# A change to a kernel

A Trainium2 kernel in Tile for eight cores. Each change is traced through the code before it is run; then its result is given, and at the end why.

## The inputs

From the reference program:

~~~python
kernel_name = 'mk_xattn_ffn_d1_seqx_r4_236a9b'
~~~

The reference program's inputs, by name, type and shape, before any split over the cores:

~~~text
x: bfloat16 [2, 1024, 256]
ctx_1024: bfloat16 [2, 154, 256]
L0_xattn_Wq: bfloat16 [256, 256]
L0_xattn_Wkv: bfloat16 [256, 512]
L0_xattn_Wout: bfloat16 [256, 256]
L0_xattn_bout: bfloat16 [256]
L0_ffn_Wg: bfloat16 [256, 8]
L0_ffn_W1: bfloat16 [8, 256, 512]
L0_ffn_W2: bfloat16 [8, 512, 256]
~~~

## The kernel

This version passes the check below.

~~~python
import numpy as np
import concourse.bass as bass
from concourse import mybir
from concourse.replica_groups import PhysicalAddress, get_dma_mask_from_physical, logical_to_physical_core_id
BF = mybir.dt.bfloat16
F32 = mybir.dt.float32
F16 = mybir.dt.float16
ALU = mybir.AluOpType
ACTF = mybir.ActivationFunctionType
AX = mybir.AxisListType
RG = [list(range(8))]
def input_shard_spec():
    return {
        "ctx_1024": ("core_a", None, None),
        "L0_xattn_Wq": (None, ("core_b", "hbm")),
    }
def _consts():
    p = np.arange(128)
    f = np.zeros((128, 260), np.float32)
    f[:, 0:128] = np.eye(128)
    for r in range(4):
        f[:, 128 + 32 * r:160 + 32 * r] = np.arange(32) / 32.0 - (0, 1, 33, 1057)[r]
    f[p, 256 + p // 32] = 1.0
    b = np.zeros((128, 565), np.float32)
    tri = BIG * (p[:, None] <= p[None, :])
    b[:, 0:128] = np.eye(128)
    b[:, 128:256] = tri
    b[:, 256:282] = BIG
    b[:, 282:308] = tri[:, 0:26]
    b[:, 308:436] = 1.0
    b[:, 436:564] = -1e30 * (p[:, None] < p[None, :])
    b[16::32, 564] = KROW
    return f, b
NC, NX = 154, 1024
HQ = 512
BIG = 1e38
KROW = 64.0
SAFE = 64.0
OCT = 22
def kernel(tc, ins, outs):
    nc = tc.nc
    import ml_dtypes
    cf, cb = _consts()
    x, ctx = ins["x"], ins["ctx_1024"]
    Wq, Wkv, Wout, bout = ins["L0_xattn_Wq"], ins["L0_xattn_Wkv"], ins["L0_xattn_Wout"], ins["L0_xattn_bout"]
    Wg, W1, W2 = ins["L0_ffn_Wg"], ins["L0_ffn_W1"], ins["L0_ffn_W2"]
    out = outs[0]
    cf_d = nc.inline_tensor(cf, name="cf_d")
    cb_d = nc.inline_tensor(cb.astype(ml_dtypes.bfloat16), name="cb_d")
    ci_d = nc.inline_tensor(np.eye(128).astype(np.float16), name="ci_d")
    PE, ACT, DVE = mybir.EngineType.PE, mybir.EngineType.Activation, mybir.EngineType.DVE
    with tc.sbuf_pool(name="w", bufs=1) as wp, tc.sbuf_pool(name="wk", bufs=2) as wk, \
            tc.psum_pool(name="ps", bufs=1) as pp:
        pid_s = nc.sync.partition_id()
        nc.scalar.preload_act_table_set("natural_log_exp_and_others")
        cbt = wp.tile([128, 565], BF, name="cbt")
        identh = wp.tile([128, 128], F16, name="identh")
        cx = wp.tile([77, 2, 256], BF, name="cx")
        wq0 = wp.tile([128, 2, 64], BF, name="wq0")
        wkv0 = wp.tile([128, 2, 2, 64], BF, name="wkv0")
        xb = wp.tile([128, 8, 256], BF, name="xb")
        nc.scalar.dma_start(out=cx[:], in_=ctx[0].rearrange("(j p) d -> p j d", p=77))
        nc.scalar.dma_start(out=cbt[:], in_=cb_d[:, :])
        nc.scalar.dma_start(out=identh[:], in_=ci_d[:, :])
        nc.scalar.dma_start(out=wq0[:], in_=Wq.rearrange("(c p) n -> p c n", p=128))
        won = wp.tile([128, 2, 256], BF, name="won")
        nc.scalar.dma_start(out=won[:], in_=Wout.rearrange("(c p) n -> p c n", p=128))
        wgb = wp.tile([128, 2, 8], BF, name="wgb")
        nc.scalar.dma_start(out=wgb[:], in_=Wg.rearrange("(c p) n -> p c n", p=128))
        goff = (pid_s % 4) * 64
        for t0, t1 in ((0, 2), (2, 4), (4, 8)):
            nc.sync.dma_start(
                out=xb[:, t0:t1, :],
                in_=x[bass.ds(pid_s // 4, 1), 128 * t0:128 * t1, :].rearrange("o (t p) d -> p (o t) d", p=128))
            if t1 == 4:
                for s_ in range(2):
                    nc.sync.dma_start(out=wkv0[:, :, s_, :],
                                      in_=Wkv[:, bass.ds(goff + 256 * s_, 64)].rearrange("(c p) n -> p c n", p=128))
        ident = cbt[:, 0:128]
        tri = cbt[:, 128:256]
        ones32 = cbt[:, 308:340]
        mask2 = cbt[:, 128:308]
        woT = wp.tile([128, 2, 4, 4, 32], BF, name="woT")
        krow = wp.tile([128, 1], F32, name="krow")
        nc.gpsimd.tensor_copy(krow[:], cbt[:, 564:565])
        wqp = wp.tile([128, 2, 4, 32], F16, name="wqp")
        wkp = wp.tile([128, 2, 4, 32], F16, name="wkp")
        wv = wp.tile([128, 2, 64], F16, name="wv")
        va = wp.tile([128, 10, 4, 32], F16, name="va")
        qz = wp.tile([128, 4, NX], F16, name="qz")
        nc.gpsimd.memset(wqp[:].rearrange("p c h d -> p (c h d)").bitcast(F32), 0.0)
        nc.gpsimd.memset(wkp[:].rearrange("p c h d -> p (c h d)").bitcast(F32), 0.0)
        nc.gpsimd.memset(qz[:].rearrange("p h n -> p (h n)").bitcast(F32)[:, 0:1024], 0.0)
        nc.gpsimd.tensor_copy(wqp[:, :, :, 0:16], wq0[:].rearrange("p c (h d) -> p c h d", h=4))
        nc.gpsimd.tensor_copy(wkp[:, :, :, 0:16], wkv0[:, :, 0, :].rearrange("p c (h d) -> p c h d", h=4))
        nc.gpsimd.tensor_copy(wv[:], wkv0[:, :, 1, :])
        nc.gpsimd.memset(woT[:].rearrange("p c g h d -> p (c g h d)").bitcast(F32), 0.0)
        nc.gpsimd.memset(va[:].rearrange("p c h d -> p (c h d)").bitcast(F32), 0.0)
        nc.gpsimd.memset(qz[:].rearrange("p h n -> p (h n)").bitcast(F32)[:, 1024:2048], 0.0)
        cft = wp.tile([128, 260], F32, name="cft")
        nc.sync.dma_start(out=cft[:], in_=cf_d[:, :])
        identf = cft[:, 0:128]
        wop0 = wp.tile([128, 4, 256], BF, name="wop0")
        wop = wp.tile([128, 4, 264], F16, name="wop")
        nc.gpsimd.memset(wop0[:].rearrange("p g n -> p (g n)").bitcast(F32), 0.0)
        wo_v = Wout.rearrange("(g h d) n -> h d g n", g=4, h=4)
        for h in range(4):
            nc.sync.dma_start(out=wop0[32 * h:32 * h + 16, :, :], in_=wo_v[h])
        bo = wp.tile([128, 256], BF, name="bo")
        nc.sync.dma_start(out=bo[:], in_=bout.rearrange("(o n) -> o n", o=1).broadcast_to([128, 256]))
        xr = wp.tile([128, 2, 256], BF, name="xr")
        for H in range(2):
            for b in range(2):
                nc.sync.dma_start(out=xr[64 * b:64 * b + 64, H, :],
                                  in_=x[b, bass.ds(pid_s * 64 + 512 * H, 64), :])
        w1t = wp.tile([128, 8, 2, 512], BF, name="w1t")
        w2t = wp.tile([128, 8, 4, 256], BF, name="w2t")
        for e in range(0, 8, 2):
            nc.sync.dma_start(out=w1t[:, e:e + 2], in_=W1[e:e + 2].rearrange("e (c p) n -> p e c n", p=128))
        for e in range(0, 8, 2):
            nc.sync.dma_start(out=w2t[:, e:e + 2], in_=W2[e:e + 2].rearrange("e (c p) n -> p e c n", p=128))
        catT = wp.tile([128, 2, NC + NX], F16, name="catT")
        kT = wp.tile([128, 1280], F16, name="kT")
        st = wp.tile([128, 8, 6], F32, name="st")
        mv = wp.tile([128, 8, 2], F32, name="mv")
        rs = wp.tile([128, 8], F32, name="rs")
        xn = wp.tile([128, 8, 256], F16, name="xn")
        epst = wp.tile([128, 1], F32, name="epst")
        xrb = wp.tile([128, 2, 256], F32, name="xrb")
        x1 = wp.tile([128, 2, 256], F32, name="x1")
        xtT = wp.tile([128, 2, 2, 128], BF, name="xtT")
        pr = wp.tile([128, 8, 2], F32, name="pr")
        pf = wp.tile([128, 8, 2], F32, name="pf")
        pwr = wp.tile([128, 8], F32, name="pwr")
        rvo = [wp.tile([128, 7, 256], BF, name=f"rvo{tt}") for tt in range(2)]
        for tt in range(2):
            nc.gpsimd.memset(rvo[tt][:].rearrange("p r d -> p (r d)").bitcast(F32), 0.0)
        nc.gpsimd.memset(pwr[:, 0:8], -0.5)
        ones16 = wp.tile([128, 128], F16, name="ones16")
        wgs = wp.tile([128, 2, 2, 8], F16, name="wgs")
        xrl = wp.tile([128, 2, 8], F32, name="xrl")
        nc.gpsimd.tensor_copy(wop[:, :, 0:256], wop0[:])
        nc.gpsimd.tensor_copy(ones16[:], cbt[:, 308:436])
        for H in range(2):
            nc.gpsimd.tensor_tensor(out=xrb[:, H, :], in0=xr[:, H, :], in1=bo[:], op=ALU.add)
        def coll(o, i, **kw):
            with tc.collective(replica_groups=RG, shared_outs=[o], sems=1) as cc:
                (r,) = cc.sems
                inc = cc.remote_dma_broadcast_einops(o, i, remote_sem=r, **kw)
                cc.wait_inc(r, inc, acquire=[o])
        def mtile(name, shape=(128, 512), dt=F32):
            return pp.tile(list(shape), dt, name=name, tag="m", bufs=2)
        def stats(t):
            nc.vector.bn_stats(out=st[:, t, :], in_=xb[:, t, :])
            nc.vector.bn_aggr(out=mv[:, t, :], in_=st[:, t, :])
        def rstd(sl):
            nc.scalar.activation(out=rs[:, sl], in_=mv[:, sl, 1], func=ACTF.Ln, bias=epst[:])
            nc.scalar.activation(out=rs[:, sl], in_=rs[:, sl], func=ACTF.Exp, scale=-0.5)
        def norm(t):
            nc.vector.tensor_scalar(out=xn[:, t, :], in0=xb[:, t, :], scalar1=mv[:, t, 0:1], scalar2=rs[:, t:t + 1],
                                    op0=ALU.subtract, op1=ALU.mult)
        def trans(t, copy):
            pt = mtile("ptx", (128, 2, 2, 128), F16)
            for u in range(2):
                for kc in range(2):
                    nc.tensor.transpose(out=pt[:, kc, u, :], in_=xn[:, t + u, 128 * kc:128 * kc + 128], identity=identh[:])
            copy(out=catT[:, :, NC + 128 * t:NC + 128 * t + 256].rearrange("p c (u k) -> p c u k", u=2), in_=pt[:])
        def proj(w, c0, n, name):
            ps = mtile(name)
            for kc in range(2):
                nc.tensor.matmul(ps[:, 0:n], lhsT=w[:, kc].rearrange("p h d -> p (h d)"),
                                 rhs=catT[:, kc, c0:c0 + n], start=kc == 0, stop=kc == 1)
            return ps
        def vproj(c0, c1):
            ps = mtile("vps")
            for c in range(c0, c1):
                n = min(128, NC + NX - 128 * c)
                for kc in range(2):
                    nc.tensor.matmul(ps[0:n, 64 * (c - c0):64 * (c - c0) + 64], lhsT=catT[:, kc, 128 * c:128 * c + n],
                                     rhs=wv[:, kc, :], start=kc == 0, stop=kc == 1)
            n = min(128, NC + NX - 128 * (c1 - 1))
            nc.vector.tensor_copy(va[0:n, c0:c1, :, 0:16],
                                  ps[0:n, 0:64 * (c1 - c0)].rearrange("p (t h d) -> p t h d", t=c1 - c0, h=4))
        def vcopy(out, in_):
            nc.vector.tensor_copy(out, in_)
        groups = []
        ORDER = [[0, 3, 1, 4, 2], [0, 1, 6, 2, 7, 3, 8, 5, 4]]
        FULL = [[0, 1], [0, 1, 2]]
        for H in range(2):
            q0 = HQ * H
            last = 4 * H + 4
            for ci, c in enumerate(ORDER[H]):
                off = max(0, 128 * (c - 1) - 26 - q0)
                for hp in range(2):
                    groups.append(dict(H=H, c=c, off=off, hp=hp, extra=c == last, n=HQ - off, stop=ci == len(ORDER[H]) - 1))
        Sps, Pt, acc = {}, {}, {}
        def emit_S(k, s=None):
            g = groups[k]
            if s is None:
                s = pp.tile([128, 2, 512], F32, name="s", tag="s", bufs=2)
            Sps[k] = s
            q0 = HQ * g["H"]
            full = g["c"] in FULL[g["H"]]
            parts = [(g["c"], 0, g["n"])]
            if g["extra"]:
                parts.append((g["c"] + 1, 154, 26))
            for c, p0, n in parts:
                for i in range(2):
                    h = g["hp"] + 2 * i
                    r = slice(0, 128) if full else slice(64 * i, 64 * i + 64)
                    nc.tensor.matmul(s[:, i, p0:p0 + n], lhsT=kT[r, 128 * c:128 * c + 128],
                                     rhs=qz[r, h, q0 + HQ - n:q0 + HQ], start=True, stop=True,
                                     tile_position=None if full else (64 * i, 0))
        def emit_exp(k):
            g = groups[k]
            if g["hp"] == 0 and k not in Pt:
                Pt[k] = wk.tile([128, 4, 512], BF, name="P", tag="P", bufs=5)
            P = Pt[k - g["hp"]]
            n = 180 if g["extra"] else g["n"]
            nc.scalar.activation(out=P[:, g["hp"]:4:2, 0:n], in_=Sps[k][:, :, 0:n], func=ACTF.Exp)
            if g["hp"] == 1:
                d = 128 * (g["c"] - 1) - 26 - HQ * g["H"]
                if g["extra"]:
                    nc.vector.tensor_tensor(out=P[:, :, 0:180], in0=P[:, :, 0:180],
                                            in1=mask2.unsqueeze(1).broadcast_to([128, 4, 180]), op=ALU.min)
                elif d >= 0:
                    nc.vector.tensor_tensor(out=P[:, :, 0:128], in0=P[:, :, 0:128],
                                            in1=tri.unsqueeze(1).broadcast_to([128, 4, 128]), op=ALU.min)
                elif d == -26:
                    nc.vector.tensor_tensor(out=P[:, :, 0:102], in0=P[:, :, 0:102],
                                            in1=tri[:, 26:128].unsqueeze(1).broadcast_to([128, 4, 102]), op=ALU.min)
        pvs, sms = {}, {}
        def emit_pv(k):
            g = groups[k]
            H, c, off = g["H"], g["c"], g["off"]
            P = Pt[k - 1]
            if c == 0 and H not in pvs:
                pvs[H] = pp.tile([128, 512], F32, name="pv", tag="pv", bufs=1)
                sms[H] = pp.tile([128, 512], F32, name="sm", tag="sm", bufs=1)
            parts = [(c, off, 0, HQ - off)]
            if g["extra"]:
                parts.append((c + 1, HQ - 26, 154, 26))
            for cc_, o, p0, n in parts:
                for h in range(4):
                    nc.tensor.matmul(pvs[H][32 * h:32 * h + 32, o:o + n], lhsT=va[:, cc_, h, :],
                                     rhs=P[:, h, p0:p0 + n], start=c == 0, stop=g["stop"], tile_position=(0, 32 * h))
        def emit_sum(k):
            g = groups[k]
            H, c, off = g["H"], g["c"], g["off"]
            P = Pt[k - 1]
            parts = [(off, 0, HQ - off)]
            if g["extra"]:
                parts.append((HQ - 26, 154, 26))
            for o, p0, n in parts:
                for h in range(4):
                    nc.tensor.matmul(sms[H][32 * h:32 * h + 32, o:o + n], lhsT=ones32, rhs=P[:, h, p0:p0 + n],
                                     start=c == 0, stop=g["stop"], tile_position=(0, 32 * h))
        oTs, recs, rvs = {}, {}, {}
        def norm_out(H, cuts):
            oTs[H] = oT = wk.tile([128, 512], F16, name="oT", tag="oT", bufs=2)
            rec = wk.tile([128, 512], F32, name="rec", tag="rec", bufs=2)
            for a, b in cuts:
                nc.scalar.activation(out=rec[:, a:b], in_=sms[H][:, a:b], func=ACTF.Ln)
            for a, b in cuts:
                nc.scalar.activation(out=rec[:, a:b], in_=rec[:, a:b], func=ACTF.Exp, scale=-1.0)
            for a, b in cuts:
                nc.vector.tensor_tensor(out=oT[:, a:b], in0=pvs[H][:, a:b], in1=rec[:, a:b], op=ALU.mult)
        def exchange(H):
            rv = wp.tile([128, 8, 64], F16, name=f"rv{H}")
            rvs[H] = rv
            coll(rv[:], oTs[H][:].rearrange("p (s f) -> p s f", s=8), rearrange="R p S f -> S p R f")
        D = {}
        def router_weights1():
            cs = mtile("cs")
            for kc in range(2):
                nc.tensor.matmul(cs[:, 0:8], lhsT=onesb, rhs=wgb[:, kc, :], start=kc == 0, stop=kc == 1)
            wgc = wp.tile([128, 2, 8], F32, name="wgc")
            for kc in range(2):
                nc.vector.scalar_tensor_tensor(out=wgc[:, kc, :], in0=cs[:, 0:8], scalar=-1.0 / 256, in1=wgb[:, kc, :],
                                               op0=ALU.mult, op1=ALU.add)
            nc.vector.tensor_copy(wgs[:, :, 0, :], wgc[:])
            nc.vector.tensor_tensor(out=wgs[:, :, 1, :], in0=wgc[:], in1=wgs[:, :, 0, :], op=ALU.subtract)
            tp = mtile("wot", (128, 2, 256), BF)
            for kc in range(2):
                for c in range(2):
                    nc.tensor.transpose(out=tp[:, kc, 128 * c:128 * c + 128], in_=won[:, c, 128 * kc:128 * kc + 128], identity=ident)
            nc.vector.tensor_copy(woT[:, :, :, :, 0:16], tp[:].rearrange("p c (g h d) -> p c g h d", g=4, h=4))
        def router_weights2():
            ww = mtile("ww")
            for g in range(4):
                for kc in range(2):
                    nc.tensor.matmul(ww[:, 16 * g:16 * g + 16], lhsT=woT[:, kc, g].rearrange("p h d -> p (h d)"),
                                     rhs=wgs[:, kc].rearrange("p s e -> p (s e)"), start=kc == 0, stop=kc == 1)
            wws = wp.tile([128, 4, 2, 8], F32, name="wws")
            nc.vector.tensor_copy(wws[:], ww[:, 0:64].rearrange("p (g s e) -> p g s e", g=4, s=2))
            nc.vector.tensor_tensor(out=wop[:, :, 256:264], in0=wws[:, :, 0, :], in1=wws[:, :, 1, :], op=ALU.add)
        def router_residual1():
            xrT = wp.tile([128, 3, 2, 128], BF, name="xrT")
            tp = mtile("xrt", (128, 3, 2, 128), BF)
            for j, src in enumerate((xr[:, 0, :], xr[:, 1, :], bo[:])):
                for kc in range(2):
                    nc.tensor.transpose(out=tp[:, j, kc, :], in_=src[:, 128 * kc:128 * kc + 128], identity=ident)
            nc.vector.tensor_copy(xrT[:], tp[:])
            D["xrT"] = xrT
        def router_residual2():
            xrT = D["xrT"]
            lp = mtile("xrl")
            for H in range(2):
                for i, j in enumerate((H, 2)):
                    for kc in range(2):
                        nc.tensor.matmul(lp[:, 16 * H:16 * H + 16], lhsT=xrT[:, j, kc, :], rhs=wgs[:, kc].rearrange("p s e -> p (s e)"),
                                         start=i + kc == 0, stop=i + kc == 2)
            xl = wp.tile([128, 2, 2, 8], F32, name="xl")
            nc.vector.tensor_copy(xl[:], lp[:, 0:32].rearrange("p (h s e) -> p h s e", h=2, s=2))
            nc.vector.tensor_tensor(out=xrl[:], in0=xl[:, :, 0, :], in1=xl[:, :, 1, :], op=ALU.add)
        def post1(H):
            y = mtile("y")
            for g in range(4):
                for b in range(2):
                    nc.tensor.matmul(y[64 * b:64 * b + 64, 0:264], lhsT=rvs[H][:, 4 * b + g, :], rhs=wop[:, g, :],
                                     start=g == 0, stop=g == 3, tile_position=(0, 64 * b))
            nc.vector.tensor_tensor(out=x1[:, H, :], in0=y[:, 0:256], in1=xrb[:, H, :], op=ALU.add)
            st2 = wk.tile([128, 6], F32, name="st2", tag="st2")
            mv2 = wk.tile([128, 2], F32, name="mv2", tag="mv2")
            ve = wk.tile([128, 1], F32, name="ve", tag="ve")
            nc.vector.bn_stats(out=st2[:], in_=x1[:, H, :])
            nc.vector.bn_aggr(out=mv2[:], in_=st2[:])
            nc.vector.tensor_scalar(out=ve[:], in0=mv2[:, 1:2], scalar1=1e-5, scalar2=None, op0=ALU.add)
            rs2 = wk.tile([128, 1], F32, name="rs2", tag="rs2")
            nc.gpsimd.tensor_tensor(out=rs2[:], in0=ve[:], in1=pwr[:, 0:1], op=ALU.pow)
            lg = wk.tile([128, 8], F32, name="lg", tag="lg")
            nc.vector.tensor_tensor(out=lg[:], in0=y[:, 256:264], in1=xrl[:, H, :], op=ALU.add)
            mx = wk.tile([128, 1], F32, name="mx", tag="mx")
            nc.vector.tensor_reduce(out=mx[:], in_=lg[:], op=ALU.max, axis=AX.X)
            nc.vector.tensor_scalar(out=lg[:], in0=lg[:], scalar1=mx[:], scalar2=0.5, op0=ALU.subtract, op1=ALU.mult)
            D["mv2", H], D["lg", H], D["rs2", H] = mv2, lg, rs2
        def post2(H):
            lg, rs2 = D["lg", H], D["rs2", H]
            ex = wk.tile([128, 8], F32, name="ex", tag="ex")
            se = wk.tile([128, 1], F32, name="se", tag="se")
            D["ex", H], D["se", H] = ex, se
            if H == 0:
                nc.scalar.activation(out=lg[:], in_=lg[:], func=ACTF.Exp, scale=rs2[:])
                nc.vector.scalar_tensor_tensor(out=ex[:], in0=lg[:], scalar=1.0, in1=lg[:], op0=ALU.mult, op1=ALU.mult, accum_out=se[:])
                return
            th = wk.tile([128, 8], F32, name="th", tag="th")
            nc.scalar.activation(out=th[:], in_=lg[:], func=ACTF.Tanh, scale=rs2[:])
            dn = wk.tile([128, 8], F32, name="dn", tag="dn")
            nc.vector.tensor_scalar(out=dn[:], in0=th[:], scalar1=-1.0, scalar2=1.0, op0=ALU.mult, op1=ALU.add)
            nc.vector.tensor_scalar(out=th[:], in0=th[:], scalar1=1.0, scalar2=0.0, op0=ALU.add, op1=ALU.max)
            nc.vector.reciprocal(out=dn[:], in_=dn[:])
            nc.vector.scalar_tensor_tensor(out=ex[:], in0=th[:], scalar=1.0, in1=dn[:], op0=ALU.mult, op1=ALU.mult, accum_out=se[:])
        def post3(H):
            ex, se = D["ex", H], D["se", H]
            nc.vector.reciprocal(out=se[:], in_=se[:])
            nc.vector.tensor_scalar(out=pr[:, :, H], in0=ex[:], scalar1=se[:], scalar2=2.0**-OCT, op0=ALU.mult, op1=ALU.max)
            nc.vector.tensor_scalar(out=pf[:, :, H], in0=pr[:, :, H].bitcast(mybir.dt.int32), scalar1=2.0**-23 / (OCT + 1),
                                    scalar2=-(127.0 - OCT) / (OCT + 1), op0=ALU.mult, op1=ALU.add)
        def post3b(H):
            xt = wk.tile([128, 256], BF, name="xt", tag="xt")
            nc.vector.tensor_scalar(out=xt[:], in0=x1[:, H, :], scalar1=D["mv2", H][:, 0:1], scalar2=D["rs2", H][:],
                                    op0=ALU.subtract, op1=ALU.mult)
            D["xt", H] = xt
        def post4(H):
            tps = mtile("tps", (128, 2, 128), BF)
            for kc in range(2):
                nc.tensor.transpose(out=tps[:, kc, :], in_=D["xt", H][:, 128 * kc:128 * kc + 128], identity=ident)
            nc.vector.tensor_copy(xtT[:, :, H, :], tps[:])
        wnat = wp.tile([128, 8, 4, 32], F16, name="wnat")
        nc.gpsimd.memset(wnat[:].rearrange("p t h d -> p (t h d)").bitcast(F32), 0.0)
        am = wp.tile([128, 3], F32, name="am")
        am4 = wp.tile([128, 4], F32, name="am4")
        nmax = wp.tile([128, 8, 4], F32, name="nmax")
        s4 = wp.tile([128, 4], F32, name="s4")
        safe = wp.tile([128, 1], mybir.dt.int32, name="safe")
        def absmax(o, i):
            nc.vector.tensor_reduce(out=o, in_=i, op=ALU.max, axis=AX.X, apply_absolute_value=True)
        def bound1():
            absmax(am4[:, 0:1], qs[:, 0:HQ])
            absmax(am4[:, 2:3], kT[:, 0:NC + HQ])
        def bound1b():
            absmax(am4[:, 3:4], kT[:, NC + HQ:NC + NX])
            absmax(am4[:, 1:2], qs[:, HQ:NX])
            nc.vector.tensor_tensor(out=am[:, 0:2], in0=am4[:, 0:3:2], in1=am4[:, 1:4:2], op=ALU.max)
            nc.vector.tensor_tensor(out=am[:, 2:3], in0=am[:, 0:1], in1=am[:, 1:2], op=ALU.mult)
        def bound2():
            bp = mtile("bp")
            nc.tensor.matmul(bp[0:1, 0:4], lhsT=am[:, 2:3], rhs=cft[:, 256:260], start=True, stop=True)
            nc.vector.tensor_scalar(out=s4[0:1, :], in0=bp[0:1, 0:4], scalar1=SAFE, scalar2=None, op0=ALU.is_le)
            nc.vector.tensor_reduce(out=safe[0:1, :], in_=s4[0:1, :], op=ALU.min, axis=AX.X)
        def guard():
            ok = nc.values_load(safe[0:1, 0:1], engines=[PE, ACT, DVE],
                                skip_runtime_bounds_check_because="the value is only compared with 0")
            with tc.If(ok == 0):
                sa, sb = Sps[12], Sps[11]
                saf, sbf = sa[:].rearrange("p a n -> p (a n)"), sb[:].rearrange("p a n -> p (a n)")
                for t in range(8):
                    for h in range(4):
                        w = 128 * t + 282
                        for c0 in range(0, w, 512):
                            c1 = min(c0 + 512, w)
                            o = saf[:, c0:c1] if c0 < 1024 else sbf[:, 0:c1 - c0]
                            d0, d1 = max(c0, w - 128), c1
                            nc.tensor.matmul(o, lhsT=qz[:, h, 128 * t:128 * t + 128], rhs=kT[:, c0:c1], start=True, stop=d0 >= d1)
                            if d0 < d1:
                                nc.tensor.matmul(o[:, d0 - c0:d1 - c0], lhsT=ident, rhs=cbt[:, 436 + d0 - w + 128:436 + d1 - w + 128],
                                                 start=False, stop=True)
                        nc.vector.tensor_reduce(out=nmax[:, t, h:h + 1], in_=saf[:, 0:min(w, 1024)], op=ALU.max, axis=AX.X)
                        if w > 1024:
                            nc.vector.tensor_reduce(out=am[:, 0:1], in_=sbf[:, 0:w - 1024], op=ALU.max, axis=AX.X)
                            nc.vector.tensor_tensor(out=nmax[:, t, h:h + 1], in0=nmax[:, t, h:h + 1], in1=am[:, 0:1], op=ALU.max)
                nc.vector.tensor_scalar(out=wnat[:, :, :, 16], in0=nmax[:], scalar1=-1.0 / KROW, scalar2=None, op0=ALU.mult)
                for t in range(8):
                    nc.tensor.matmul(saf[:, 128 * t:128 * t + 128], lhsT=wnat[:, t].rearrange("p h d -> p (h d)"), rhs=identh[:],
                                     start=True, stop=True)
                for H in range(2):
                    nc.vector.tensor_tensor(out=qs[:, HQ * H:HQ * H + HQ], in0=qs[:, HQ * H:HQ * H + HQ],
                                            in1=sa[:, H, :], op=ALU.add)
                    q_spread(H)
                for k in range(12):
                    if k < 10:
                        Pt[k] = Pt[8]
                    emit_S(k, (sa, sb)[k % 2])
                    emit_exp(k)
                    if k < 10 and k % 2:
                        emit_pv(k)
                        emit_sum(k)
                emit_S(12, sa)
        onesb = cbt[:, 308:436]
        qs = wp.tile([128, NX], F16, name="qs")
        def q_spread(H):
            for h in range(4):
                r = slice(32 * h, 32 * h + 32)
                nc.vector.tensor_copy(qz[r, h, HQ * H:HQ * H + HQ], qs[r, HQ * H:HQ * H + HQ])
        Y = wp.tile([128, 8, 2, 256], BF, name="Y")
        units = [(ep, H) for H in range(2) for ep in range(4)]
        F, ys = {}, {}
        def ffn1(ui, js=(0, 1)):
            ep, H = units[ui]
            for j in js:
                if j == 0:
                    F[ui] = pp.tile([128, 2, 4, 128], F32, name="hps", tag="s", bufs=2)
                ffn1_mm(F[ui][:, j], ui, j)
        def ffn1_mm(o, ui, j):
            ep, H = units[ui]
            for fc in range(4):
                for kc in range(2):
                    nc.tensor.matmul(o[:, fc, :], lhsT=w1t[:, 2 * ep + j, kc, 128 * fc:128 * fc + 128],
                                     rhs=xtT[:, kc, H, :], start=kc == 0, stop=kc == 1)
        def ffn1_early(ui, j):
            if j == 0:
                F[ui] = wk.tile([128, 2, 4, 128], F16, name="pre", tag="pre", bufs=2)
            o = mtile("hs", (128, 4, 128))
            ffn1_mm(o, ui, j)
            nc.vector.tensor_copy(F[ui][:, j], o[:])
        def ffn_gelu(ui):
            hT = wk.tile([128, 2, 4, 128], BF, name="hT", tag="hT", bufs=8)
            nc.scalar.activation(out=hT[:], in_=F[ui][:], func=ACTF.Gelu)
            F[ui] = hT
        def ffn2(ui, js=(0, 1)):
            ep, H = units[ui]
            for j in js:
                if j == 0:
                    ys[ui] = pp.tile([128, 2, 256], F32, name="yps", tag="pv" if ui == 2 else "m", bufs=1 if ui == 2 else 2)
                for fc in range(4):
                    nc.tensor.matmul(ys[ui][:, j, :], lhsT=F[ui][:, j, fc, :], rhs=w2t[:, 2 * ep + j, fc, :],
                                     start=fc == 0, stop=fc == 3)
        def ffn_keep(ui):
            ep, H = units[ui]
            nc.scalar.copy(out=Y[:, 2 * ep:2 * ep + 2, H, :], in_=ys[ui][:])
        man = tc.manual_schedule(engines={ACT, PE})
        man.__enter__()
        if True:
            nc.vector.memset(epst[:], 1e-5)
            nc.vector.memset(kT[:, NC + NX:1280], 0.0)
            cps = mtile("cps", (128, 2, 2, 128), BF)
            for j in range(2):
                for kc in range(2):
                    nc.tensor.transpose(out=cps[:, kc, j, 0:77], in_=cx[:, j, 128 * kc:128 * kc + 128], identity=ident[0:77, 0:77])
            nc.scalar.copy(out=catT[:, :, 0:NC].rearrange("p c (j k) -> p c j k", j=2), in_=cps[:, :, :, 0:77])
            stats(0)
            stats(1)
            rstd(slice(0, 2))
            stats(2)
            stats(3)
            rstd(slice(2, 4))
            ps = proj(wkp, 0, NC, "kps")
            nc.scalar.activation(out=kT[:, 0:NC], in_=ps[:, 0:NC], func=ACTF.Identity, bias=krow[:])
            norm(0)
            norm(1)
            trans(0, nc.scalar.copy)
            norm(2)
            norm(3)
            trans(2, nc.scalar.copy)
            for t in range(4, 8):
                stats(t)
            rstd(slice(4, 8))
            ps = mtile("qps")
            for j in range(2):
                for kc in range(2):
                    nc.tensor.matmul(ps[:, 256 * j:256 * j + 256], lhsT=wqp[:, kc].rearrange("p h d -> p (h d)"),
                                     rhs=catT[:, kc, NC + 256 * j:NC + 256 * j + 256], start=kc == 0, stop=kc == 1)
            nc.scalar.mul(out=qs[:, 0:HQ], in_=ps[:], mul=0.25)
            ps = proj(wkp, NC, HQ, "kps")
            nc.scalar.activation(out=kT[:, NC:NC + HQ], in_=ps[:], func=ACTF.Identity, bias=krow[:])
            norm(4)
            norm(5)
            q_spread(0)
            emit_S(0)
            emit_S(1)
            vproj(0, 5)
            norm(6)
            norm(7)
            def q_late():
                ps = proj(wqp, NC + HQ, HQ, "qps")
                nc.vector.tensor_scalar(out=qs[:, HQ:2 * HQ], in0=ps[:], scalar1=0.25, scalar2=None, op0=ALU.mult)
                q_spread(1)
            def k_late():
                ps = proj(wkp, NC + HQ, HQ, "kps")
                nc.vector.tensor_scalar(out=kT[:, NC + HQ:NC + 2 * HQ], in0=ps[:], scalar1=krow[:], scalar2=None, op0=ALU.add)
            hooks = {
                0: [lambda: trans(4, vcopy)],
                1: [lambda: trans(6, vcopy)],
                2: [k_late, bound1],
                3: [lambda: vproj(5, 9), lambda: vproj(9, 10)],
                5: [q_late, bound1b],
                11: [lambda: norm_out(0, [(0, 512)]), lambda: exchange(0), router_weights1, router_residual1],
                13: [router_weights2, router_residual2],
                16: [lambda: post1(0)],
                20: [lambda: post2(0), lambda: post3b(0), lambda: post3(0)],
                21: [lambda: post4(0)],
                22: [lambda: ffn1_early(0, 0)],
                23: [lambda: ffn1_early(0, 1)],
                24: [lambda: ffn1_early(1, 0)],
            }
            NG = len(groups)
            pend, pends = [], []
            for k in range(NG):
                emit_exp(k)
                if k == 10:
                    bound2()
                if k == 11:
                    guard()
                if k + 2 < NG:
                    emit_S(k + 2)
                lag = 3 if 10 <= k < 14 else 1
                new = pend and groups[pend[0]]["H"] < groups[k]["H"]
                if pends and pends[0] not in pend and (pends[0] <= k - lag - 1 or new):
                    emit_sum(pends.pop(0))
                while pend and (pend[0] <= k - lag or new):
                    emit_pv(pend.pop(0))
                    if new:
                        while pends:
                            emit_sum(pends.pop(0))
                        new = False
                if groups[k]["hp"] == 1:
                    pend.append(k)
                    pends.append(k)
                for f in hooks.get(k, []):
                    f()
            while pends:
                emit_sum(pends.pop(0))
            while pend:
                emit_pv(pend.pop(0))
            norm_out(1, [(0, 256), (256, 512)])
        exchange(1)
        ffn1(2)
        ffn1_early(1, 1)
        ffn1(3)
        ffn_gelu(0)
        ffn_gelu(1)
        post1(1)
        ffn2(0)
        ffn_gelu(2)
        ffn_keep(0)
        post2(1)
        post3(1)
        post3b(1)
        ffn2(1)
        ffn_gelu(3)
        ffn_keep(1)
        ffn2(2, (0,))
        post4(1)
        ffn2(2, (1,))
        ffn_keep(2)
        rp = wp.tile([128, 8, 2], F32, name="rp")
        coll(rp[:], pf[:], rearrange="R p S f -> S p R f")
        ffn1(4)
        ffn_gelu(4)
        NR = 4
        cn = wp.tile([128, NR], F32, name="cn")
        val = rp[:].rearrange("p r f -> p (r f)")
        A, B = (0,), (1,)
        steps = [[(ffn2, 3, A), (ffn2, 3, B)],
                 [(ffn1, 5, A), (ffn1, 5, B), (ffn1, 6, A)],
                 [(ffn1, 6, B), (ffn2, 4, A), (ffn2, 4, B)],
                 [(ffn1, 7, A), (ffn1, 7, B), (ffn2, 5, A)]]
        acts = [[(ffn_keep, 3)], [(ffn_gelu, 5)], [(ffn_gelu, 6), (ffn_keep, 4)], [(ffn_gelu, 7)]]
        part = None
        for r in range(NR):
            for f, u, js in steps[r]:
                f(u, js)
            thr = cft[:, 128 + 32 * r:160 + 32 * r]
            cmp_ = wk.tile([128, 32, 16], F16, name="cmp", tag="cmp")
            tot = pp.tile([128, 512], F32, name="tot", tag="sm", bufs=1)
            v = val.unsqueeze(1).broadcast_to([128, 32, 16])
            t_ = thr.unsqueeze(2).broadcast_to([128, 32, 16])
            if r == 0:
                nc.vector.tensor_tensor(out=cmp_[:], in0=v, in1=t_, op=ALU.is_ge)
            else:
                nc.vector.scalar_tensor_tensor(out=cmp_[:], in0=v, scalar=cn[:, r - 1:r], in1=t_, op0=ALU.subtract, op1=ALU.is_ge)
            c8 = wk.tile([128, 32, 8], F16, name="c8", tag="c8")
            nc.vector.tensor_tensor(out=c8[:], in0=cmp_[:, :, 0:8], in1=cmp_[:, :, 8:16], op=ALU.add)
            for j in range(8):
                nc.tensor.matmul(tot[:, 0:32], lhsT=ones16[:], rhs=c8[:, :, j], start=j == 0, stop=j == 7)
            for f, u in acts[r]:
                f(u)
            if r < NR - 1:
                nv = wk.tile([128, 16], F32, name="nv", tag="nv")
                if r == 0:
                    nc.vector.tensor_scalar(out=nv[:], in0=val, scalar1=32.0, scalar2=None, op0=ALU.mult)
                else:
                    nc.vector.tensor_scalar(out=nv[:], in0=val, scalar1=cn[:, r - 1:r], scalar2=32.0, op0=ALU.subtract, op1=ALU.mult)
                val = nv[:]
            ind = wk.tile([128, 32], F32, name="ind", tag="ind")
            nc.vector.tensor_scalar(out=ind[:], in0=tot[:, 0:32], scalar1=256.0, scalar2=None, op0=ALU.is_ge, op1=ALU.add,
                                    accum_out=cn[:, r:r + 1])
            w_ = 32.0 ** -(r + 1)
            lo = wk.tile([128, 1], F32, name="lo", tag="lo")
            if r == 0:
                nc.vector.tensor_scalar(out=lo[:], in0=cn[:, 0:1], scalar1=w_, scalar2=-sum(32.0 ** -(q + 1) for q in range(NR)),
                                        op0=ALU.mult, op1=ALU.add)
            else:
                nc.vector.scalar_tensor_tensor(out=lo[:], in0=cn[:, r:r + 1], scalar=w_, in1=part, op0=ALU.mult, op1=ALU.add)
            part = lo[:]
        tha = wp.tile([128, 8], F32, name="tha")
        coll(tha[:].rearrange("p (r f) -> p r f", f=1), part, repeat="R p f -> S p R f")
        ffn2(5, B)
        ffn_keep(5)
        ffn2(6)
        ffn_keep(6)
        ffn2(7)
        ffn_keep(7)
        sel = wp.tile([128, 8, 2], F32, name="sel")
        nc.vector.tensor_tensor(out=sel[:], in0=pf[:], in1=tha[:].unsqueeze(2).broadcast_to([128, 8, 2]), op=ALU.is_ge)
        key = wp.tile([128, 8, 2], F32, name="key")
        nc.vector.scalar_tensor_tensor(out=key[:], in0=sel[:], scalar=2.0**-40, in1=pr[:], op0=ALU.max, op1=ALU.mult)
        km = wp.tile([128, 2], F32, name="km")
        nc.vector.tensor_reduce(out=km[:], in_=key[:].rearrange("p e t -> p t e"), op=ALU.max, axis=AX.X)
        gt = wp.tile([128, 2, 8, 2], BF, name="gt")
        dgs = wp.tile([128, 2, 8, 128], BF, name="dgs")
        occ = tc.collective(replica_groups=RG, shared_outs=[rvo[0][:], rvo[1][:]], sems=2)
        oc = occ.__enter__()
        oc.wait_entry_barrier(synchronizes=[rvo[0][:], rvo[1][:]])
        for tt in range(2):
            nc.vector.scalar_tensor_tensor(out=gt[:, tt], in0=key[:, :, tt].unsqueeze(2).broadcast_to([128, 8, 2]),
                                           scalar=km[:, tt:tt + 1], in1=pr[:, :, tt].unsqueeze(2).broadcast_to([128, 8, 2]),
                                           op0=ALU.is_equal, op1=ALU.mult)
            of = wp.tile([128, 256], BF, name=f"of{tt}")
            acc_ = pp.tile([128, 512], F32, name="acc_", tag=("pv", "sm")[tt], bufs=1)
            for e0, e1 in ((0, 4), (4, 8)):
                nc.vector.tensor_tensor(out=dgs[:, tt, e0:e1].rearrange("p e (i j) -> p e i j", j=2),
                                        in0=ident.rearrange("p (i j) -> p i j", j=2).unsqueeze(1).broadcast_to([128, e1 - e0, 64, 2]),
                                        in1=gt[:, tt, e0:e1].unsqueeze(2).broadcast_to([128, e1 - e0, 64, 2]), op=ALU.mult)
            for e in range(8):
                nc.tensor.matmul(acc_[:, 0:256], lhsT=dgs[:, tt, e, :], rhs=Y[:, e, tt, :], start=e == 0, stop=e == 7)
            nc.vector.tensor_tensor(out=of[:], in0=acc_[:, 0:256], in1=x1[:, tt, :], op=ALU.add)
            for arm in tc.SwitchCoreId([mybir.EngineType.Pool], n=128):
                rank = arm.logical % 8
                phys = [logical_to_physical_core_id(arm.logical - rank + r, arm.node_id_4) for r in range(8)]
                if rank:
                    to = PhysicalAddress.from_phys(phys[0], node_id=arm.node_id_4)
                    oc.remote_dma(rvo[tt][:, rank - 1, :], of[:], remote_sem=oc.sems[tt], pid=to.pnc, routing_id=to.rid,
                                  dma_engine_mask=get_dma_mask_from_physical(phys[rank], phys[0]))
                else:
                    oc.wait_inc(oc.sems[tt], sum(get_dma_mask_from_physical(p, phys[0]).bit_count() for p in phys[1:]),
                                acquire=[rvo[tt][:]])
            for b in range(2):
                nc.scalar.dma_start(out=out[b, 512 * tt:512 * tt + 64, :], in_=of[64 * b:64 * b + 64, :])
            for b in range(2):
                nc.sync.dma_start(out=out[b, 512 * tt + 64:512 * tt + 512, :].rearrange("(r i) d -> i r d", r=7),
                                  in_=rvo[tt][64 * b:64 * b + 64, :, :])
        occ.__exit__(None, None, None)
        man.__exit__(None, None, None)
~~~

## The check

Each version is built for the chip and then run in the instruction-level simulator with its race detector on. The run must end, and the outputs must be finite and agree with the reference within bounds. A version can fail by a data race, a semaphore race, a deadlock, NaN or inf, wrong values, a read of memory that it has not written, or a refusal by the build. The simulator fills memory that was never written with NaN and refuses most reads of bytes that still belong to an earlier tile. Tile gives a tile its slot at its first write; tiles of one tag take their slots in the order in which the code first writes them, while other ready work may be reordered; a deadlock over slots is found when the kernel is built. The race detector takes semaphore waits and drains, with what follows from them, as order. Queue order serves between TensorE's matmuls and transposes, except in the row-tile case below; on another engine it does not order a compute instruction's write after an earlier compute instruction's read, whatever the distance. It also counts as data races, when nothing orders them, two engines on one PSUM bank and 32-partition quadrant, reads included; two matmuls from different row tiles of one tiling mode into one bank and quadrant; and two Pool instructions in which different Q7 cores both read or both write the same 16 partitions, the cores being counted from each operand's start partition. A wait on an engine's compute instruction covers its earlier compute instructions. Most reads of SBUF or PSUM bytes last written under another tensor's name are refused, padding included.

## Change 1, to the kernel above

~~~diff
--- before.py
+++ after.py
@@ -132,9 +132,9 @@
         pr = wp.tile([128, 8, 2], F32, name="pr")
         pf = wp.tile([128, 8, 2], F32, name="pf")
         pwr = wp.tile([128, 8], F32, name="pwr")
-        rvo = [wp.tile([128, 7, 256], BF, name=f"rvo{tt}") for tt in range(2)]
+        rvo = [wp.tile([128, 8, 256], BF, name=f"rvo{tt}") for tt in range(2)]
         for tt in range(2):
-            nc.gpsimd.memset(rvo[tt][:].rearrange("p r d -> p (r d)").bitcast(F32), 0.0)
+            nc.gpsimd.memset(rvo[tt][:, 1:8, :].rearrange("p r d -> p (r d)").bitcast(F32), 0.0)
         nc.gpsimd.memset(pwr[:, 0:8], -0.5)
         ones16 = wp.tile([128, 128], F16, name="ones16")
         wgs = wp.tile([128, 2, 2, 8], F16, name="wgs")
@@ -649,14 +649,15 @@
         nc.vector.tensor_reduce(out=km[:], in_=key[:].rearrange("p e t -> p t e"), op=ALU.max, axis=AX.X)
         gt = wp.tile([128, 2, 8, 2], BF, name="gt")
         dgs = wp.tile([128, 2, 8, 128], BF, name="dgs")
-        occ = tc.collective(replica_groups=RG, shared_outs=[rvo[0][:], rvo[1][:]], sems=2)
+        parts = [rvo[tt][64 * b:64 * b + 64, 1:8] for tt in range(2) for b in range(2)]
+        occ = tc.collective(replica_groups=RG, shared_outs=parts, sems=4)
         oc = occ.__enter__()
-        oc.wait_entry_barrier(synchronizes=[rvo[0][:], rvo[1][:]])
+        oc.wait_entry_barrier(synchronizes=parts)
         for tt in range(2):
             nc.vector.scalar_tensor_tensor(out=gt[:, tt], in0=key[:, :, tt].unsqueeze(2).broadcast_to([128, 8, 2]),
                                            scalar=km[:, tt:tt + 1], in1=pr[:, :, tt].unsqueeze(2).broadcast_to([128, 8, 2]),
                                            op0=ALU.is_equal, op1=ALU.mult)
-            of = wp.tile([128, 256], BF, name=f"of{tt}")
+            of = rvo[tt][:, 0, :]
             acc_ = pp.tile([128, 512], F32, name="acc_", tag=("pv", "sm")[tt], bufs=1)
             for e0, e1 in ((0, 4), (4, 8)):
                 nc.vector.tensor_tensor(out=dgs[:, tt, e0:e1].rearrange("p e (i j) -> p e i j", j=2),
@@ -664,21 +665,25 @@
                                         in1=gt[:, tt, e0:e1].unsqueeze(2).broadcast_to([128, e1 - e0, 64, 2]), op=ALU.mult)
             for e in range(8):
                 nc.tensor.matmul(acc_[:, 0:256], lhsT=dgs[:, tt, e, :], rhs=Y[:, e, tt, :], start=e == 0, stop=e == 7)
-            nc.vector.tensor_tensor(out=of[:], in0=acc_[:, 0:256], in1=x1[:, tt, :], op=ALU.add)
+            nc.vector.tensor_tensor(out=of, in0=acc_[:, 0:256], in1=x1[:, tt, :], op=ALU.add)
             for arm in tc.SwitchCoreId([mybir.EngineType.Pool], n=128):
                 rank = arm.logical % 8
                 phys = [logical_to_physical_core_id(arm.logical - rank + r, arm.node_id_4) for r in range(8)]
-                if rank:
-                    to = PhysicalAddress.from_phys(phys[0], node_id=arm.node_id_4)
-                    oc.remote_dma(rvo[tt][:, rank - 1, :], of[:], remote_sem=oc.sems[tt], pid=to.pnc, routing_id=to.rid,
-                                  dma_engine_mask=get_dma_mask_from_physical(phys[rank], phys[0]))
-                else:
-                    oc.wait_inc(oc.sems[tt], sum(get_dma_mask_from_physical(p, phys[0]).bit_count() for p in phys[1:]),
-                                acquire=[rvo[tt][:]])
+                for b in range(2):
+                    i, o = 2 * tt + b, rvo[tt][64 * b:64 * b + 64, 1:8]
+                    if rank:
+                        to = PhysicalAddress.from_phys(phys[0], node_id=arm.node_id_4)
+                        oc.remote_dma(o[:, rank - 1, :], of[64 * b:64 * b + 64], remote_sem=oc.sems[i], pid=to.pnc, routing_id=to.rid,
+                                      dma_engine_mask=get_dma_mask_from_physical(phys[rank], phys[0]))
+                    else:
+                        oc.wait_inc(oc.sems[i], sum(get_dma_mask_from_physical(p, phys[0]).bit_count() for p in phys[1:]),
+                                    acquire=[o])
+            if tt == 0:
+                for b in range(2):
+                    nc.scalar.dma_start(out=out[b, 0:64, :], in_=of[64 * b:64 * b + 64])
+            r0 = 1 - tt
             for b in range(2):
-                nc.scalar.dma_start(out=out[b, 512 * tt:512 * tt + 64, :], in_=of[64 * b:64 * b + 64, :])
-            for b in range(2):
-                nc.sync.dma_start(out=out[b, 512 * tt + 64:512 * tt + 512, :].rearrange("(r i) d -> i r d", r=7),
-                                  in_=rvo[tt][64 * b:64 * b + 64, :, :])
+                nc.sync.dma_start(out=out[b, 512 * tt + 64 * r0:512 * tt + 512, :].rearrange("(r i) d -> i r d", i=64),
+                                  in_=rvo[tt][64 * b:64 * b + 64, r0:8, :])
         occ.__exit__(None, None, None)
         man.__exit__(None, None, None)
~~~

### Trace

1. Hunks in order.
   - a) `rvo[tt]` grows from `[128, 7, 256]` to `[128, 8, 256]` bf16, and the Pool memset covers rows 1:8 only.
   - b) `parts` lists four views, `rvo[tt][64b:64b+64, 1:8]`. They become `shared_outs` and `synchronizes`, and `sems` goes from 2 to 4.
   - c) `of` stops being a tile and becomes `rvo[tt][:, 0, :]`. The DVE add writes it.
   - d) Each arm of the core switch does two half-tile `remote_dma` calls, or two `wait_inc` calls, with semaphore `2*tt + b`.
   - e) The ACT output DMA stays for `tt == 0` only. The sync output DMA starts at row `r0 = 1 - tt`.

2. Space. Each `rvo` goes from 3584 to 4096 bytes per partition, which adds 1024 for the pair. The two `of{tt}` tiles, 512 bytes each, are gone. The net change is zero.

3. The memset view `rvo[tt][:, 1:8, :].rearrange("p r d -> p (r d)").bitcast(F32)`. Rows 1 to 7 are adjacent, so they merge into 1792 bf16 elements at element offset 256. As F32 that is 896 elements at offset 128, on a row of 1024. Start and length are both whole words, and the partition step is a whole row. The instruction writes SBUF from Pool, which is legal. Rows 1:8 therefore hold zeros on every core.

4. Who writes row 0 before it is read? It is no longer memset. Its readers are `remote_dma(... of[64 * b:64 * b + 64] ...)`, the ACT store for tt=0, and the sync store for tt=1. The writer is `nc.vector.tensor_tensor(out=of, in0=acc_[:, 0:256], in1=x1[:, tt, :], op=ALU.add)`, which covers all 128 partitions and 256 columns and stands before all three readers in the text. The access history of the `rvo` tile carries this dependency. The bytes carry the name `rvo{tt}` at both write and read. For tt=0 the sync store uses `r0 = 1`, so it never reads row 0. No read of unwritten memory follows.

5. Legality of that DVE add. It has one PSUM input (`acc_`), one SBUF input (`x1`) and a bf16 output in SBUF at byte offset 0 of a tile, 512 bytes per partition. There is only one PSUM tensor input, as the Trainium skill (PSUM page) requires, and no narrow PSUM write is involved.

6. Does the local write of row 0 collide with remote writes landing on core 0? A remote write from rank r goes to `o[:, rank - 1, :]` with `o = rvo[tt][64b:64b+64, 1:8]`. Rank 1 hits tile row 1, rank 4 row 4 and rank 7 row 7. Row 0 is bytes 0 to 511 of the partition and remote rows occupy bytes 512 to 4095. The sets are disjoint, even as bounding intervals, so the DVE write needs no order with remote arrivals.

7. Memset on core 0 against remote arrivals. `oc.wait_entry_barrier(synchronizes=parts)` now names the four parts. For each tt, b=0 covers partitions 0–63 and b=1 covers 64–127, rows 1:8 in both. Together they are exactly the memset area, and `shared_outs` names the same four parts, so the memset comes before the barrier for every byte that a remote core may write. Row 0 is left out, and no remote core writes it.

8. Indices of the semaphores. `i = 2 * tt + b` gives 0, 1 for tt=0 and 2, 3 for tt=1, inside `sems=4`. For each semaphore, ranks 1 to 7 each send one transfer. The wait asks for the sum of `get_dma_mask_from_physical(p, phys[0]).bit_count()` over those seven. Could a single wait be met by a mixture of transfers? Semaphore 0 counts only tt=0, b=0, and its wait is the full total, so every increment must have arrived. That avoids the shared-semaphore hazard in the DMA page of the Trainium skill, where early engine completions of a second DMA fill the count of a first.

9. Does a half-size transfer still give one increment per mask bit? The source is `[64, 256]` and the destination is `[64, 256]`. The passing code used the same total for 128 partitions. The DMA page says SWDGE engines all post whatever the shape. For HWDGE the sequencer makes up the rest. On either account the total does not depend on shape, and 64 divides by every power of two up to 16. The body of `remote_dma` is not printed, so this count rests on those statements rather than on its code.

10. Queue behaviour on Pool. On core 0 the order is waits on sems 0, 1, then 2, 3. On rank r it is sends on 0, 1, then 2, 3. Senders wait for their own `of` and the entry barrier, neither of which depends on core 0 passing a `wait_inc` of this gather. Core 0's `of` for tt=1 is a DVE write to the other tile, needing `acc_` and `x1`, and not Pool. No cycle is visible.

11. Output stores, tt=0, core 0. ACT writes `out[b, 0:64]` from row 0. Sync writes `out[b, 64:512]`, where `i=64` gives r=7, from `rvo[0][64b:64b+64, 1:8]`, shape `[64, 7, 256]` on both sides. Tile row r carries rank r and lands at 64 r, as before. The reader overlaps the `acquire=[o]` of its own half, so it follows that wait.

12. Output stores, tt=1. `r0 = 0`, so the target is `out[b, 512:1024]` with r=8 and the source is `[64, 8, 256]`. Row 0 goes to 512:576, and rows 1 to 7 go to 576:1024. The removed ACT store wrote exactly 512:576, so nothing is left unwritten and nothing is written twice. The read region overlaps the DVE add on row 0 and the acquired part on rows 1:8. Both are recorded accesses of this tile, so the sync DMA gets a wait for each. The source is contiguous within a partition and ends at byte 4096, the row's end. Partitions come from dim 0 only.

13. Other cores. Rank 3 stores zeros or its own row 0 in the same places. Its rows 1:8 were zeroed by the memset and its row 0 by the add, so all bytes are finite and written.

14. Pool instructions on the same partitions. The two halves are DMA transfers, moved by the SDMA engines and not read by Q7 lanes as operands, so the start at partition 64 is not a compute-operand shift.

15. Python names. `parts` at kernel level does not reach `emit_S`, `emit_pv` or `emit_sum`, which bind their own. `i` and `o` are not free variables of any later closure. `of` is an access pattern here, and `of[64 * b:64 * b + 64]` slices dim 0, like `o[:, fc, :]` on a view in `ffn1_mm`.

16. Weighing. The riskiest new access is the tt=1 sync store reading row 0 and remotely written rows together; the DVE write `out=of` and the per-half `acquire=[o]` close it. What stays open is whether the builder accepts several parts of one tile as `shared_outs`, whose check is not printed. Nothing printed refuses it. A pass is the forecast, with a build refusal as the next most likely result.

Verdict before the run: it passes the check (chance of passing: 80 in 100).

### Result

The version passed the check.

## Why change 1 passed

A near version read memory that it had not written, or went out of bounds:

~~~text
concourse.bass_interp.WorkerFailure: Worker process crashed during simulation: 1 (exit code 1), 2 (exit code 1), 3 (exit code 1), 4 (exit code 1), 5 (exit code 1), 6 (exit code 1), 7 (exit code 1), 8 (exit code 1)
Worker 1 raised ValueError: of0_1366: access pattern [[16384, 2], [1, 16384]] at element offset 0, with 2-byte elements, spans bytes [0, 32768) of each partition, counted from the tensor's first byte there, but the tensor's bytes there are [0, 512). On trn2 a run past the end does not wrap into the next partition: it lands on whatever is allocated after the tensor in the same one. Keep the access inside the tensor, or allocate one tensor that covers the whole range
[cut]
~~~

From that version to this one (the hunks that bear on the fault; 4 others are left out):

~~~diff
--- before.py
+++ after.py
@@ -681,8 +679,11 @@
                         oc.wait_inc(oc.sems[i], sum(get_dma_mask_from_physical(p, phys[0]).bit_count() for p in phys[1:]),
                                     acquire=[o])
-            nc.scalar.dma_start(out=out[:, 512 * tt:512 * tt + 64, :], in_=of[:].rearrange("(b i) d -> b i d", b=2))
+            if tt == 0:
+                for b in range(2):
+                    nc.scalar.dma_start(out=out[b, 0:64, :], in_=of[64 * b:64 * b + 64])
+            r0 = 1 - tt
             for b in range(2):
-                nc.sync.dma_start(out=out[b, 512 * tt + 64:512 * tt + 512, :].rearrange("(r i) d -> i r d", r=7),
-                                  in_=rvo[tt, b][64 * b:64 * b + 64, :, :])
+                nc.sync.dma_start(out=out[b, 512 * tt + 64 * r0:512 * tt + 512, :].rearrange("(r i) d -> i r d", i=64),
+                                  in_=rvo[tt][64 * b:64 * b + 64, r0:8, :])
         occ.__exit__(None, None, None)
         man.__exit__(None, None, None)
~~~

The place that could most easily have broken is the ACT store for `tt == 0`. It now reads `of = rvo[tt][:, 0, :]`, and its two 64-partition halves go to different `out[b]`. The kept form is `for b in range(2)` with `in_=of[64 * b:64 * b + 64]`. Each DMA then has 64 partitions in dim 0 and 256 contiguous elements per partition, inside the tile.

The near version used one DMA, `of[:].rearrange("(b i) d -> b i d", b=2)`, on a `[128, 256]` tile. Dim 0 was `b`, with a step of 64 × 256 = 16384 elements, and the rest merged to `[1, 16384]`. That is the message's `[[16384, 2], [1, 16384]]`. At 2 bytes it spans 32768 bytes in a partition that holds 512.

The deciding rule is that an SBUF operand's partitions come from dim 0 alone. The message states its consequence, that a run past the end does not wrap into the next partition, and the Trainium skill's DMA page states the rule itself.

The tt=1 row 0 goes through the sync store `rvo[tt][64 * b:64 * b + 64, r0:8, :]`, also sliced per `b`. It is ordered after the DVE add and after the count behind `acquire=[o]`. The near version's pattern on a chip is not run.

The trace in hindsight. The forecast was right. Step 12 applied the deciding rule, "Partitions come from dim 0 only", but to the sync store alone. Step 11 passed the ACT store without it.

Step 10 is false in "On core 0 the order is waits on sems 0, 1, then 2, 3". `wait_inc` here only announces a count and executes nothing on Pool. Later reads of `o` wait for it, so the absence of a cycle still holds.

Step 15 is false in "slices dim 0, like `o[:, fc, :]`", because that expression indexes dim 1.

Steps 9 and 16 rested on code not printed. The pass settles both in the simulator: the half-tile sends meet the mask total, and four parts are accepted as `shared_outs`.

To carry over. When stores of an SBUF tile are merged or split, write out each DMA's pattern and check that only dim 0 moves across partitions; an SBUF-side `(b i) d -> b i d` view breaks this.
